# A change to a kernel

A Trainium2 kernel in raw Bass. Each change is traced through the code before it is run; then its result is given, and at the end why.

## The inputs

From the reference program:

~~~python
kernel_name = 'mk_flamingo_gated_d1_seqx_r4_f1fa02'
~~~

The reference program's inputs, by name, type and shape:

~~~text
x: float32 [4, 512, 512]
ctx_2048: float32 [4, 512, 512]
g_xattn: float32 [1]
g_ffn: float32 [1]
L0_xattn_ln_w: float32 [512]
L0_xattn_ln_b: float32 [512]
L0_xattn_wq: float32 [2048, 512]
L0_xattn_wq_scale: float32 []
L0_xattn_q_in_scale: float32 [512]
L0_xattn_wqx: float32 [2048, 512]
L0_xattn_wqx_scale: float32 []
L0_xattn_qx_in_scale: float32 [512]
L0_xattn_wk: float32 [1024, 512]
L0_xattn_wk_scale: float32 []
L0_xattn_k_in_scale: float32 [512]
L0_xattn_wv: float32 [1024, 512]
L0_xattn_wv_scale: float32 []
L0_xattn_v_in_scale: float32 [512]
L0_xattn_w_kv_x: float32 [2048, 512]
L0_xattn_qln_w: float32 [128]
L0_xattn_qln_b: float32 [128]
L0_xattn_kln_w: float32 [128]
L0_xattn_kln_b: float32 [128]
L0_xattn_qxln_w: float32 [128]
L0_xattn_qxln_b: float32 [128]
L0_xattn_kxln_w: float32 [128]
L0_xattn_kxln_b: float32 [128]
L0_xattn_wproj: float32 [512, 4096]
L0_xattn_proj_w_scale: float32 []
L0_xattn_proj_in_scale: float32 []
L0_xattn_proj_smooth: float32 [4096]
L0_ffn_w_gate_up: float32 [4096, 512]
L0_ffn_w_down: float32 [512, 2048]
~~~

## The kernel

This version passes the check below. Parts that the changes do not touch are left out, as marked.

~~~python
from contextlib import ExitStack
import concourse.bass as bass
from concourse import mybir
ALU = mybir.AluOpType
ACT = mybir.ActivationFunctionType
AX = mybir.AxisListType.X
F32 = mybir.dt.float32
F16 = mybir.dt.float16
# ... lines 9 to 15 stand in the diff
NT = NB * 4
NIT = NB * NG
SLOTS = 16
NSLOT = NIT * SLOTS
NHC = NIT * 4
VSCALE = 2.0 ** -11
XSCALE = 2.0 ** -14
# ... lines 23 to 39 stand in the diff
    "rstd": (10,),
    "norm": (13, 14, 15, 16),
    "turn": (20, 36, 52, 60),
# ... lines 43 to 51 stand in the diff
SPLIT = (23, 29)
COLS = [(0, 256, 0), (256, 512, 1), (512, 640, 2), (640, 768, 3)]
def tiles_at(n):
    it, j = divmod(n - GEMM_AT + 2 * SLOTS, SLOTS)
# ... lines 56 to 59 left out
        it, j = divmod(n - HEADS_AT[o] + SLOTS, SLOTS)
# ... lines 61 to 63 left out
def prep_at(n):
    out = []
    for kt in range(4):
        it, j = divmod(n - PREP_HI[kt] + 2 * SLOTS, SLOTS)
        if j == 0 and 0 < it < NG:
            out.append((it, kt))
    return out
def kv_at(n, what):
    it, j = divmod(n - KV_AT[what] + 2 * SLOTS, SLOTS)
    return [it] if j == 0 and 0 < it < NG else []
def x_steps(n, what):
    b, at = divmod(n, NG * SLOTS)
    if not 0 <= b < NB - 1:
        return []
    return [(b + 1, t) for t, when in enumerate(X_AT[what]) if when == at]
def out_at(n):
    hc, t = divmod(n - PVLAG, 4)
    return [hc] if 0 <= hc < NHC and t == 1 else []
# ... lines 82 to 86 left out
SUMS = [("sum", "wgu", j, j) for j in range(32)] + [("sum", "wd", j, 32 + j) for j in range(16)]
SPLITS = [("split", "wp", j, j) for j in range(32)]
JOBS = [t for i in range(16) for t in SUMS[3 * i:3 * i + 3] + SPLITS[2 * i:2 * i + 2]]
JOBS += [("scale", None, 0, 0)]
JOBS += [("tern", "wgu", j, j) for j in range(32)] + [("tern", "wd", j, 32 + j) for j in range(16)]
K0 = 5 * NG
# ... lines 93 to 104 stand in the diff
    store, summed = {}, {}
    def up(name, m):
        count[name] = count.get(name, 0) + (16 if name.startswith(("l_st", "raw")) else 1)
        value[name, m] = count[name]
    for k in range(K0):
        up(f"raw_ld{k % 2}", k)
    for m, (what, _, _, _) in enumerate(JOBS):
        i = (K0 + m) % 2
        before[m] = (store.get(i), summed.get(i))
        if what != "scale":
# ... lines 115 to 121 left out
        elif what == "split":
# ... lines 123 to 126 left out
JV, JB = job_tables()
def ring_tables():
    order = []
    for n in range(FIRST, PAST):
# ... lines 131 to 136 stand in the diff
BANK, OLDER = ring_tables()
def xy_value(b, kt, v):
# ... lines 139 to 145 left out
    def wait_ge(self, sem, value):
        if value > self.passed.get(sem, 0):
            self.passed[sem] = value
            self.e.wait_ge(self.sems[sem], value)
    def done(self, instruction):
        self.links += 1
        instruction.then_inc(self.sems[self.name], 1)
        self.e.wait_ge(self.sems[self.name], self.links)
SEMS = (
# ... lines 155 to 165 stand in the diff
    ws = nc.dram_tensor("ws", (NG, 128, 8192), F16, kind="Internal").ap()
    catd = nc.dram_tensor("catd", (NB, 128, 32, S), F16, kind="Internal").ap()
    wpld = nc.dram_tensor("wpld", (128, 32, 512), F16, kind="Internal").ap()
    wgt = nc.dram_tensor("wgt", (128, 32, 512), BF16, kind="Internal").ap()
    wdt = nc.dram_tensor("wdt", (128, 16, 512), BF16, kind="Internal").ap()
    with ExitStack() as top:
        psum = top.enter_context(nc.psum_tensor("psum", [128, 8, 512], F32))
        def sbt(stack, name, shape, dt):
# ... lines 174 to 180 stand in the diff
        ratio, rins = c("ratio", [128, 4, 4]), c("rins", [128, 4, 4])
        ysc, ybi = c("ysc", [128, 4, 4]), c("ybi", [128, 4, 4])
# ... lines 183 to 187 left out
        hr2 = c("hr2", [128, 4])
        aco = c("aco", [128, 32])
# ... lines 190 to 195 stand in the diff
        cmx, wmx = c("cmx", [128, 4, 2]), c("wmx", [128, 8, 2])
        cfa, wfa = c("cfa", [128, 4]), c("wfa", [128, 8])
        kfac = [c(f"kfac{i}", [128, 4]) for i in range(4)]
        cpt = c("cpt", [128, 4])
        lsum, flag = c("lsum", [128, 35]), c("flag", [128, 1], mybir.dt.int32)
        raw = [c(f"raw{i}", [128, 1024]) for i in range(2)]
# ... lines 202 to 209 left out
        xh = [a(f"xh{i}", [128, 4, 6, 128]) for i in range(2)]
        ast, bst = [a(f"ast{i}", [128, 2, 6]) for i in range(2)], [a(f"bst{i}", [128, 6]) for i in range(2)]
        ars, brs = [a(f"ars{i}", [128, 2, 4]) for i in range(2)], [a(f"brs{i}", [128, 2, 2]) for i in range(2)]
# ... lines 213 to 219 left out
        psm, prs = a("psm", [128, 8]), a("prs", [128, 8])
# ... lines 221 to 223 left out
        phase_b = ExitStack()
        bb = lambda name, shape, dt=F32: sbt(phase_b, name, shape, dt)
# ... lines 226 to 231 stand in the diff
        sl = [bb(f"sl{i}", [128, 512]) for i in range(2)]
        fo = [bb(f"fo{i}", [128, 512]) for i in range(2)]
        wpl = bb("wpl", [128, 32, 512], F16)
        wds = bb("wds", [128, 16, 512], BF16)
        hh = bb("hh", [128, 2048])
        hq = bb("hq", [128, 2048], BF16)
        hqt = [bb(f"hqt{i}", [128, 16, 128], BF16) for i in range(2)]
# ... lines 239 to 241 left out
        xr2 = [raw[i][:, 0:512] for i in range(2)]
        late_src = {"wgu": wgu, "wd": wd, "wp": wp}
        SB = lambda n: psum[:, n % 4, :]
        OB = psum[:, 4, :]
        PJ = psum[:, 0, :]
        TR = psum[:, 1, :].bitcast(BF16)
# ... lines 248 to 253 stand in the diff
            b, g = divmod(it, NG)
            return it, s, b, s // 2 * 16 + g * 2 + s % 2
# ... lines 256 to 258 left out
        def attention_over(q):
            for name, value in (("pv", NHC), ("o_q", NHC), ("lo", NSLOT), ("hi", NSLOT), ("exp", NSLOT),
                                ("vx_lo", NIT * 4), ("hd_lo", NIT * 6), ("a_n", NIT * 4), ("b_n", NIT * 4),
# ... lines 262 to 272 left out
        def sp_program(handle):
# ... lines 274 to 281 left out
            def load_raw(it, kt):
                k = it * 5 + kt
                q.wait_ge("w_dn", k - 1)
                src = wkv[it] if kt == 4 else w4[it][:, kt * 768:(kt + 1) * 768]
# ... lines 286 to 407 left out
        def pe_program(handle):
            q = Queue(handle, "pe_own", s)
            e = q.e
            def free_bank(use):
                if use in OLDER:
                    kind, i = OLDER[use]
                    if kind == "A":
                        q.wait_ge("a_n", i + 1)
                    elif kind == "B":
                        q.wait_ge("vx_lo", i + 1)
# ... lines 418 to 425 stand in the diff
                    free_bank(("X", 4 * b + kt))
                q.wait_ge("const", 96)
                for t in range(4):
                    q.wait_ge("x_n", 4 * b + t + 1)
                    ins = e.transpose(bank[:, t * 128:(t + 1) * 128], xt[:, t, kt * 128:(kt + 1) * 128], idf[:])
                ins.then_inc(s["x_tr"], 1)
            def gemm(it, tt, part):
# ... lines 433 to 449 left out
                bank = psum[:, BANK["A" if part < 2 else "B", n], :]
                ts = slice(tt * 128, (tt + 1) * 128)
                if part < 3:
                    for v, o0, c0, c1 in ([(0, 0, 0, 256)], [(1, 256, 256, 512)],
                                          [(2, 0, 512, 640), (3, 128, 640, 768)])[part]:
                        for kt in range(4):
                            for h in range(2):
                                ins = e.matmul(bank[:, o0:o0 + c1 - c0], xv[:, v, kt * 512 + tt * 128:kt * 512 + (tt + 1) * 128],
# ... lines 458 to 484 left out
            def pv(hc, t):
# ... lines 486 to 491 left out
                src, v = pt[hc % 2], vx[it % 3] if att else vs[it % 3]
                for k, (u, w) in enumerate(((0, 0), (0, 1), (1, 0))):
                    ins = e.matmul(OB, v[:, t, u, :], src[:, w, t, :], start=t == 0 and k == 0, stop=t == 3 and k == 2)
# ... lines 495 to 497 left out
            def project(T, k0, k1):
                u = T // 2
                rows = cat[u % 2][:, :, T % 2 * 128:(T % 2 + 1) * 128]
                if k0 == 0:
                    q.wait_ge(f"cat_ld{u % 2}", 16 * (u // 2 + 1))
                    q.wait_ge("x1", T)
                    if T == 0:
                        q.wait_ge("l_hi", JV["l_hi", LAST_SPLIT])
                        q.wait_ge("flag", 1)
                        flag_value.append(e.value_load(flag[0:1, 0:1], min_val=0, max_val=1))
# ... lines 508 to 511 left out
                with e.If(flag_value[0] != 0):
                    e.wait_ge(s["wpl_ld"], 16)
                    for kt in range(32):
# ... lines 515 to 520 stand in the diff
                    ins = e.transpose(TR[:, kt * 128:(kt + 1) * 128], h1b[:, kt * 128:(kt + 1) * 128], idb[:])
                ins.then_inc(s["h1_tr"], 1)
            def gate_up(T, k):
                n = T * 4 + k
                pa, pu = AB[n % 2]
                q.wait_ge("h1t", T + 1)
                q.wait_ge("wg_ld", 32)
                q.wait_ge("hh", n - 1)
                for dst, c0 in ((pa, k * 512), (pu, 2048 + k * 512)):
                    for kt in range(4):
                        ins = e.matmul(dst, h1t[T % 2][:, kt, :], wgs[:, kt, c0:c0 + 512], start=kt == 0, stop=kt == 3)
                ins.then_inc(s["gu"], 1)
            def turn_h2(T, half_):
                n = T * 2 + half_
                q.wait_ge("hq", n + 1)
                q.wait_ge("hqt", n)
                for k in range(8):
                    c0 = half_ * 1024 + k * 128
                    ins = e.transpose(TR2[:, k * 128:(k + 1) * 128], hq[:, c0:c0 + 128], idb[:])
                ins.then_inc(s["h2_tr"], 1)
            def down(T):
                q.wait_ge("hqt", T * 2 + 2)
                q.wait_ge("wd_ld", 16)
                q.wait_ge("fin", T)
                for k in range(16):
                    ins = e.matmul(DN, hqt[T % 2][:, k, :], wds[:, k, :], start=k == 0, stop=k == 15)
# ... lines 547 to 552 stand in the diff
                hc, t = divmod(n - PVLAG, 4)
                if 0 <= hc < NHC:
                    for u in PVS[t]:
                        pv(hc, u)
                for it, tt, half in tiles_at(n):
                    gemm(it, tt, 2 * half)
                    gemm(it, tt, 2 * half + 1)
                for it, o in heads_at(n):
# ... lines 561 to 566 stand in the diff
                    project(0, EARLY[k], EARLY[k + 1])
            for T in range(NT + 2):
                if T == 0:
                    project(T, 31, 32)
                elif T < NT:
# ... lines 572 to 584 left out
                if T == 0:
# ... lines 586 to 588 left out
                    q.wait_ge("a_n", NIT * 4)
                    q.wait_ge("b_n", NIT * 4)
# ... lines 591 to 593 left out
                if 0 < T < NT:
                    turn_h1(T)
# ... lines 596 to 603 stand in the diff
            def ctx_part(b, kt):
                q.wait_ge("ctx_ld", 16 * (b + 1))
                q.wait_ge("cxp", b)
                e.tensor_reduce(cpt[:, kt:kt + 1], xt[:, kt, :], AX, ALU.max,
                                apply_absolute_value=True).then_inc(s["cx_pt"], 1)
            def ctx_max(b):
# ... lines 610 to 616 stand in the diff
                                       ALU.mult, ALU.subtract).then_inc(s["cx_lo"], 1)
            def group_factors(it):
                b, g = divmod(it, NG)
                f = kfac[it % 4]
                q.wait_ge("cxf", b + 1)
                q.wait_ge("wxf", g + 1)
                q.wait_ge("b_rs", (it - 3) * 4)
                q.wait_ge("o_y", (it - 3) * 4)
                q.done(e.tensor_scalar(f[:, 0:1], cmx[:, b, 1:2], wmx[:, g, 1:2], 2.0 ** -20, ALU.mult, ALU.mult))
                q.done(e.reciprocal(f[:, 1:2], f[:, 0:1]))
                q.done(e.tensor_scalar(f[:, 1:2], f[:, 1:2], (EPS * D) ** 0.5, None, ALU.mult))
# ... lines 628 to 633 stand in the diff
                for c0, c1, v in COLS:
                    q.wait_ge("w_hi", (it * 4 + kt) * 4 + v + 1)
                    ins = e.scalar_tensor_tensor(wb[i][:, 1, kt, c0:c1], r[:, c0:c1], ratio[:, v, kt:kt + 1],
                                                 wb[i][:, 0, kt, c0:c1], ALU.mult, ALU.subtract)
                ins.then_inc(s["w_dn"], 1)
            def kv_part(it):
                k = it * 5 + 4
                q.wait_ge(f"raw_ld{k % 2}", JV[f"raw_ld{k % 2}", k])
# ... lines 642 to 648 stand in the diff
                e.scalar_tensor_tensor(wkvb[i][:, 1], raw[k % 2][:].rearrange("p (k n) -> p k n", k=4),
                                       wfa[:, it:it + 1], wkvb[i][:, 0], ALU.mult, ALU.subtract).then_inc(s["w_dn"], 1)
# ... lines 651 to 656 left out
            def x_norm(b, t):
                q.wait_ge("x_rs", b + 1)
                e.tensor_scalar(xt[:, t, :], xt[:, t, :], xmv[:, t, 0:1], xr[:, t, 3:4],
                                ALU.subtract, ALU.mult).then_inc(s["x_n"], 1)
# ... lines 661 to 666 left out
            def x_quant(b, k):
                part, step = divmod(k, 5)
                v, half_ = divmod(part, 2)
                src = xq[b % 2][:, v, half_ * 1024:(half_ + 1) * 1024]
# ... lines 671 to 685 left out
            def x_quant_first(v):
                q.wait_ge("xy", xy_value(0, 3, v))
                src = xq[0][:, v, :]
                tmp = pt[0][:, 0].rearrange("p t s -> p (t s)").bitcast(BF16)
                to_e4m3(src, tmp, src.bitcast(F16)).then_inc(s["x_q"], 1)
            def v_lo(it, tt):
                n, ix = it * 4 + tt, it % 3
                bank = psum[:, BANK["B", n], :]
# ... lines 694 to 698 left out
            def stats_a(it, tt):
# ... lines 700 to 702 left out
                bank = psum[:, BANK["A", n], :].rearrange("p (a h i) -> p a i h", a=2, h=2)
                e.bn_stats(ast[n % 2][:, 0, :], bank[:, 0])
                e.bn_stats(ast[n % 2][:, 1, :], bank[:, 1]).then_inc(s["a_st"], 1)
            def stats_b(it, tt):
# ... lines 707 to 709 left out
                bank = psum[:, BANK["B", n], :].rearrange("p (h i) -> p i h", h=2)
                e.bn_stats(bst[n % 2][:], bank[:, 0:128, :]).then_inc(s["b_st"], 1)
# ... lines 712 to 735 stand in the diff
                e.tensor_reduce(nmx[:, n % 8:n % 8 + 1], SB(n), AX, ALU.max, negate=True).then_inc(s["mx"], 1)
            def recip(n):
                k = slice(n % 8, n % 8 + 1)
                q.wait_ge("exp", n + 1)
                e.reciprocal(psm[:, k], psm[:, k]).then_inc(s["rc"], 1)
            def lo(n):
                k = n % 4
                q.wait_ge("hi", n + 1)
                e.scalar_tensor_tensor(pp[k][:, 1, :], SB(n), prs[:, n % 8:n % 8 + 1], pp[k][:, 0, :],
                                       ALU.mult, ALU.subtract).then_inc(s["lo"], 1)
            def out_step(pair, step):
# ... lines 747 to 749 left out
                if step == 0:
                    ins = e.tensor_scalar(y, y, 448.0, -448.0, ALU.min, ALU.max)
                elif step == 1:
                    q.wait_ge("o_q", 2 * pair)
                    ins = e.tensor_scalar(tmp.bitcast(U16), y.bitcast(U16), 0x7F80, None, ALU.bitwise_and)
                elif step == 2:
                    ins = e.tensor_scalar(tmp, tmp, 24.0, 0.375, ALU.mult, ALU.max)
                else:
                    ins = e.tensor_tensor(y, y, tmp, ALU.add)
                ins.then_inc(s["o_w"], 1)
            def job(m):
                what, src, j, _ = JOBS[m]
# ... lines 762 to 776 left out
                else:
                    q.wait_ge("l_hi", JV["l_hi", m])
                    if stored is not None:
                        q.wait_ge(f"l_st{i}", JV[f"l_st{i}", stored])
                        q.wait_ge("l_ab", JV["l_ab", summed])
                    e.tensor_tensor(o.bitcast(F16)[:, 0:512], f, wps[:, j, :], ALU.subtract).then_inc(s["l_lo"], 1)
            def weight_sums():
                q.wait_ge("l_sum", JV["l_sum", LAST_SUM])
                q.done(e.tensor_reduce(wsc[:, 0:1], wsum[:, 0:32], AX, ALU.add))
                e.tensor_reduce(wsc[:, 1:2], wsum[:, 32:48], AX, ALU.add).then_inc(s["l_r"], 1)
# ... lines 787 to 800 stand in the diff
                q.wait_ge(f"x2_ld{T % 2}", 16 * (T // 2 + 1))
                q.wait_ge("fin", T - 2)
                e.scalar_tensor_tensor(xx[:], PJ, cproj[:], xr2[T % 2], ALU.mult, ALU.add).then_inc(s["x1"], 1)
                q.wait_ge("x1", T + 1)
                q.done(e.bn_stats(fst[:], xx[:]))
                e.bn_aggr(fmv[:], fst[:]).then_inc(s["f_mv"], 1)
                q.wait_ge("f_rs", T + 1)
                q.done(e.tensor_scalar(h1[:], xx[:], fmv[:, 0:1], frs[:, 1:2], ALU.subtract, ALU.mult))
                q.done(e.tensor_reduce(m[:, 0:1], h1[:], AX, ALU.max, apply_absolute_value=True))
# ... lines 810 to 815 left out
                e.tensor_scalar(h1b[:], h1[:], MAGIC, 127.0, ALU.subtract, ALU.min).then_inc(s["h1b"], 1)
            def gate(T, k):
                n = T * 4 + k
                m, cols = am[T % 3], slice(k * 512, (k + 1) * 512)
# ... lines 820 to 829 left out
            def quant_h(T):
# ... lines 831 to 837 left out
                for half_ in range(2):
                    part = slice(half_ * 1024, (half_ + 1) * 1024)
                    e.tensor_scalar(hh[:, part], hh[:, part], m[:, 1:2], MAGIC, ALU.mult, ALU.add).then_inc(s["h2m"], 1)
                for half_ in range(2):
                    part = slice(half_ * 1024, (half_ + 1) * 1024)
                    q.wait_ge("h2m", 2 * T + half_ + 1)
                    q.wait_ge("h2_tr", (T - 1) * 2 + half_ + 1)
                    e.tensor_scalar(hq[:, part], hh[:, part], MAGIC, 127.0, ALU.subtract, ALU.min).then_inc(s["hq"], 1)
                e.tensor_scalar(m[:, 3:4], m[:, 2:3], tg[:, 1:2], None, ALU.mult).then_inc(s["m3"], 1)
            def finish(T):
                q.wait_ge("dn", T + 1)
                q.wait_ge("m3", T + 1)
                q.wait_ge(f"o_st{T % 2}", 16 * (T // 2))
                e.scalar_tensor_tensor(fo[T % 2][:], DN, am2[T % 3][:, 3:4], x1[T % 3][:],
                                       ALU.mult, ALU.add).then_inc(s["fin"], 1)
# ... lines 853 to 858 stand in the diff
            e.tensor_tensor(cproj[:], scal_s[:, 4:5], scal_s[:, 5:6], ALU.mult)
            e.tensor_reduce(ha[:], hln_s[:].rearrange("p a (b o) -> p (a b) o", o=1), AX, ALU.max,
                            apply_absolute_value=True).then_inc(s["pre_v"], 1)
# ... lines 862 to 869 stand in the diff
            hmv2 = hm[:].rearrange("p (a b) -> p a b", b=2)
            e.tensor_tensor(cv[:], scal_s[:, 0:4], rcm[:], ALU.mult)
            e.scalar_tensor_tensor(hm2[:], hmv2[:, :, 0], float(D) ** 0.5, hmv2[:, :, 1], ALU.mult, ALU.add)
# ... lines 873 to 882 left out
            for t in range(4):
                x_norm(0, t)
# ... lines 885 to 892 stand in the diff
            q.wait_ge("pre_f", 1)
# ... lines 894 to 912 stand in the diff
            for n in range(FIRST, PAST):
                ph, j = divmod(n, SLOTS)
                if 0 <= n - 1 < NSLOT:
                    recip(n - 1)
                if 0 <= n < NSLOT:
                    row_max(n)
                if 0 <= n - 2 < NSLOT:
                    lo(n - 2)
# ... lines 921 to 931 left out
                for k, step in enumerate(("clip", "field", "step", "add")):
                    for pair in pairs_at(n, OUT_AT[step]):
# ... lines 934 to 941 stand in the diff
                    kv_lo(it)
                if j == FACTORS_AT and 0 < ph + 2 < NIT:
                    group_factors(ph + 2)
                for b, t in x_steps(n, "stats"):
                    x_stats(b, t)
                for b, t in x_steps(n, "norm"):
                    x_norm(b, t)
                for b, k in x_steps(n, "quant"):
                    x_quant(b, k)
                for b, kt in x_steps(n, "bound"):
                    ctx_part(b, kt)
                for b, _ in x_steps(n, "cxp"):
                    ctx_max(b)
                for b, _ in x_steps(n, "cxf"):
# ... lines 956 to 972 stand in the diff
                if T >= 2:
                    finish(T - 2)
# ... lines 975 to 978 left out
        def act_program(handle):
# ... lines 980 to 988 left out
            def v_hi(it, tt):
                n, ix = it * 4 + tt, it % 3
                bank = psum[:, BANK["B", n], :]
# ... lines 992 to 994 left out
                e.activation(vx[ix][:, tt, 0, :], bank[:, 384:512], ACT.Copy, scale=XSCALE).then_inc(s["vh"], 1)
            def head_y(it, o):
# ... lines 997 to 1000 left out
                e.activation(y32[n % 2][:], psum[:, BANK["T", n], :], ACT.Identity, bias=hb[:, vec:vec + 1],
                             scale=hw[:, vec:vec + 1]).then_inc(s["y32"], 1)
            def exps(n):
                k = slice(n % 8, n % 8 + 1)
# ... lines 1005 to 1010 stand in the diff
                e.activation(pp[n % 4][:, 0, :], SB(n), ACT.Copy, scale=prs[:, n % 8:n % 8 + 1]).then_inc(s["hi"], 1)
            def o_out(hc):
                it, k, _, ft = out_place(hc)
                q.wait_ge("pv", hc + 1)
                q.wait_ge(f"cat_st{hc // 2 % 3}", 16 * (hc // 6))
                f = kfac[it % 4][:, k:k + 1] if k >= 2 else aco[:, ft:ft + 1]
                q.wait_ge("gf", it + 1)
                e.activation(cy[hc // 2 % 3][:, hc % 2 * 512:(hc % 2 + 1) * 512], OB, ACT.Copy,
                             scale=f).then_inc(s["o_y"], 1)
            def job(m):
                what, _, j, col = JOBS[m]
                i = (K0 + m) % 2
                f, o = raw[i][:, 0:512], raw[i][:, 512:1024]
                if what == "sum":
                    q.wait_ge(f"raw_ld{i}", JV[f"raw_ld{i}", K0 + m])
                    e.activation(f, f, ACT.Abs, accum_out=wsum[:, col:col + 1]).then_inc(s["l_sum"], 1)
                elif what == "split":
                    q.wait_ge("l_lo", JV["l_lo", m])
                    e.activation(f, o.bitcast(F16)[:, 0:512], ACT.Abs, accum_out=lsum[:, j:j + 1]).then_inc(s["l_ab"], 1)
            q.wait_ge("const", 96)
            e.activation(tg[:], scal_s[:, 6:8], ACT.Tanh).then_inc(s["pre_a"], 1)
            for v in range(4):
                for kt in range(4):
# ... lines 1034 to 1043 stand in the diff
                for it, o in heads_at(n - 1):
                    head_y(it, o)
                for b, kt in x_steps(n - 1, "turn"):
                    x_turned(b, kt, 0)
                    x_turned(b, kt, 1)
# ... lines 1049 to 1056 stand in the diff
            def copy_h1(T):
                q.wait_ge("h1_tr", T + 1)
                q.wait_ge("gu", (T - 2) * 4 + 4)
                e.activation(h1t[T % 2][:].rearrange("p k t -> p (k t)"), TR[:, 0:512], ACT.Copy).then_inc(s["h1t"], 1)
            def silu(T, k):
                n = T * 4 + k
                q.wait_ge("gu", n + 1)
                q.wait_ge("hh", n - 1)
                e.activation(sl[n % 2][:], AB[n % 2][0], ACT.Silu, scale=am[T % 3][:, 2:3]).then_inc(s["sl"], 1)
            def copy_h2(T, half_):
                n = T * 2 + half_
                q.wait_ge("h2_tr", n + 1)
# ... lines 1069 to 1082 left out
                if 0 < T < NT:
                    copy_h1(T)
# ... lines 1085 to 1093 stand in the diff
                e.tensor_scalar(ctxh[:, 0, kt, :], xt[:, kt, :], cfa[:, b:b + 1], 1.0,
                                ALU.mult, ALU.mult).then_inc(s["cx_hi"], 1)
            def prep_w(it, kt):
                k, i = it * 5 + kt, it % 2
                r = raw[k % 2]
                q.wait_ge(f"raw_ld{k % 2}", JV[f"raw_ld{k % 2}", k])
# ... lines 1100 to 1105 stand in the diff
            def kv_hi(it):
                k, i = it * 5 + 4, it % 2
# ... lines 1108 to 1113 stand in the diff
                v, m = xmv[:, :, 1], mhalf[:, 0:4]
                r = [xr[:, :, k] for k in range(4)]
                q.wait_ge("x_mv", 4 * b + 4)
                q.wait_ge("pre_h", 1)
                q.wait_ge("x_n", 4 * b)
                q.done(e.tensor_scalar(r[0], v, 1.0, EPS, ALU.mult, ALU.add))
# ... lines 1120 to 1150 left out
            def head_lo(it, o):
                j, n = HEAD_ORDER[o], it * 6 + o
# ... lines 1153 to 1164 stand in the diff
                q.wait_ge("o_w", hc // 2 * 4 + 4)
                e.tensor_tensor(y.bitcast(F16), y, tmp, ALU.subtract).then_inc(s["o_q"], 1)
            def job(m):
                what, _, j, _ = JOBS[m]
                i = (K0 + m) % 2
                if what == "split":
                    q.wait_ge(f"raw_ld{i}", JV[f"raw_ld{i}", K0 + m])
                    e.tensor_scalar(wps[:, j, :], raw[i][:, 0:512], 1.0, 1.0, ALU.mult, ALU.mult).then_inc(s["l_hi"], 1)
            q.wait_ge("pre_v", 1)
            q.done(e.partition_all_reduce(rcm[:], cm[:], 128, RMAX))
            e.partition_all_reduce(hm[:], ha[:], 128, RMAX).then_inc(s["pre_p"], 1)
            x_rstd(0)
            q.wait_ge("pre_r", 1)
# ... lines 1178 to 1191 stand in the diff
                    else:
                        rstd_b(it, tt)
# ... lines 1194 to 1196 left out
                for k in range(2):
                    for pair in pairs_at(n, OUT_AT["sub"][k]):
# ... lines 1199 to 1222 stand in the diff
                q.done(e.tensor_scalar(frs[:, 0:1], fmv[:, 1:2], 1.0, EPS, ALU.mult, ALU.add))
                e.tensor_tensor(frs[:, 1:2], frs[:, 0:1], mhalf[:, 0:1], ALU.pow).then_inc(s["f_rs"], 1)
# ... lines 1225 to 1272 left out
~~~

## The check

Each version is built for the chip and then run in the instruction-level simulator with its race detector on. The run must end, and the outputs must be finite and agree with the reference within bounds. A version can fail by a data race, a semaphore race, a deadlock, NaN or inf, wrong values, a read of memory that it has not written, or a refusal by the build. The simulator fills memory that was never written with NaN and refuses most reads of bytes that still belong to an earlier tile.

## Change 1, to the kernel above

~~~diff
--- before.py
+++ after.py
@@ -9,7 +9,6 @@
 BF16 = mybir.dt.bfloat16
 U16 = mybir.dt.uint16
 RMAX = bass.bass_isa.ReduceOp.max
-RADD = bass.bass_isa.ReduceOp.add
 EPS = 1e-5
 MAGIC = 12582912.0
 NB, S, DM, D, NG = 4, 512, 512, 128, 8
@@ -23,17 +22,19 @@
 PSCALE = 2.0 ** 11
 HEAD_VEC = [0, 0, 1, 1, 2, 3]
 HEAD_ORDER = [4, 0, 1, 5, 2, 3]
-FIRST, PAST = -26, NSLOT + 20
+FIRST, PAST = -28, NSLOT + 20
 PVLAG = 9
 PVS = ((0, 1), (2, 3), (), ())
 GEMM_AT = 7
 TILES = ((0, 0), (0, 1), (1, 0), (1, 1), (2, 0), (2, 1), (3, 0), (3, 1))
 HEADS_AT = (9, 12, 14, 16, 18, 22)
 FACTORS_AT = 7
-PREP_HI = (-8, -5, -2, 1)
-KV_AT = {"part": 3, "whole": 4, "fac": 6, "hi": 6, "lo": 7}
+PREP_HI = (-10, -6, -4, -1)
+KV_AT = {"part": 2, "spread": 3, "whole": 4, "fac": 5, "hi": 5, "lo": 6}
 OUT_AT = {"clip": 17, "field": 18, "step": 19, "add": 20, "sub": (21, 23), "store": 26}
-JOBS_FROM = 92
+JOBS_FROM, TERN_FROM = 92, 309
+SCALE_AT = {"sum": 303, "whole": 308, "fac": 310}
+FLAG_AT = {"sum": 306, "whole": 324, "fac": 326}
 X_AT = {
     "load": (1,),
     "stats": (4, 6, 8, 10),
@@ -43,9 +44,10 @@
     "ctx": (62,),
     "quant": tuple(range(62, 102)),
     "bound": (70, 72, 74, 76),
-    "cxp": (78,),
-    "cxw": (79,),
-    "cxf": (82,),
+    "cxp": (82,),
+    "cxs": (83,),
+    "cxw": (84,),
+    "cxf": (86,),
     "parts": (102, 102, 103, 103),
 }
 EARLY = (0, 8, 16, 24, 31)
@@ -93,12 +95,12 @@
 LAST_SPLIT = max(m for m, job in enumerate(JOBS) if job[0] == "split")
 LAST_SUM = max(m for m, job in enumerate(JOBS) if job[0] == "sum")
 def job_slots():
-    at = {JOBS_FROM + m * 8 // 3: m for m in range(len(JOBS))}
+    scale = JOBS.index(("scale", None, 0, 0))
+    at = {JOBS_FROM + m * 8 // 3: m for m in range(scale)}
+    at.update({TERN_FROM + (m - scale) * 8 // 3: m for m in range(scale, len(JOBS))})
     at[JOBS_FROM - 4] = -1
     return at
 JOB_AT = job_slots()
-SCALE_AT = [n for n, m in JOB_AT.items() if m >= 0 and JOBS[m][0] == "scale"][0]
-FLAG_AT = [n for n, m in JOB_AT.items() if m == LAST_SPLIT][0] + 4
 def job_tables():
     value, before = {}, {}
     count = {}
@@ -131,6 +133,8 @@
         order += [("AB"[half], it * 4 + tt) for it, tt, half in tiles_at(n)]
         order += [("T", it * 6 + o) for it, o in heads_at(n)]
         order += [("X", 4 * b + kt) for b, kt in x_steps(n, "turn")]
+        order += [("W", it) for it in kv_at(n, "whole")] + [("C", b) for b, _ in x_steps(n, "cxw")]
+        order += [("S", 0)] * (n == SCALE_AT["whole"]) + [("F", 0)] * (n == FLAG_AT["whole"])
     bank = {use: 5 + i % 3 for i, use in enumerate(order)}
     older = {use: order[i - 3] for i, use in enumerate(order) if i >= 3}
     return bank, older
@@ -155,11 +159,11 @@
     "const x_ld ctx_ld w_ld0 w_ld1 raw_ld0 raw_ld1 w_st0 w_st1 cat_st0 cat_st1 cat_st2 l_st0 l_st1 "
     "wg_ld wd_ld wpl_ld cat_ld0 cat_ld1 x2_ld0 x2_ld1 o_st0 o_st1 "
     "pre_v pre_p pre_a pre_h pre_r pre_f pre_w const_ready x_mv x_rs x_n x_tr xy x_w x_q "
-    "cx_pt cxp cxw cxf cx_hi cx_lo wxp wxw wxf wx_hi w_hi w_dn gf "
+    "cx_pt cxp cxs cxw cxf cx_hi cx_lo wxp wxs wxw wxf wx_hi wm wc w_hi w_dn gf "
     "ga gb vh vx_lo a_st b_st a_rs b_rs a_n b_n hd_tr y32 hd_hi hd_lo "
     "scores mx exp rc sc hi lo tr0 tr1 tr2 tr3 pv o_y o_w o_q "
     "l_sum l_r l_ar l_sc l_t2 l_hi l_lo l_ab l_fr l_fa flag "
-    "pj x1 f_mv f_rs h1b h1_tr h1t gu sl hh hx h2m hq m3 h2_tr hqt dn fin "
+    "id_b pj x1 f_mv f_rs h1b h1_tr h1t gu sl hh hx h2m hq m3 h2_tr hqt dn fin "
     "pe_own dve_own act_own pool_own sp_own"
 ).split()
 def flamingo(nc, x, ctx, w4, wkv, lnp, insc, hln, smooth, scal, wp, wgu, wd, ident, out):
@@ -174,7 +178,7 @@
             return stack.enter_context(nc.sbuf_tensor(name, shape, dt))
         c = lambda name, shape, dt=F32: sbt(top, name, shape, dt)
         idf = c("idf", [128, 128])
-        idb = c("idb", [128, 128], BF16)
+        ones, spread = c("ones", [128, 128]), c("spread", [128, 2, 128])
         lnp_s, insc_s, hln_s = c("lnp_s", [128, 8]), c("insc_s", [128, 4, 4]), c("hln_s", [128, 4, 2])
         smo_s, scal_s = c("smo_s", [128, 32]), c("scal_s", [128, 8])
         cm, rcm = c("cm", [128, 4]), c("rcm", [128, 4])
@@ -190,6 +194,7 @@
         tg, cproj = c("tg", [128, 2]), c("cproj", [128, 1])
         wsum = c("wsum", [128, 48])
         wsc = c("wsc", [128, 8])
+        wmean = c("wmean", [128, 2, 5])
         wbt = c("wbt", [128, 2, 8192], F16)
         xqt = c("xqt", [128, 2, 4, 2048], BF16)
         wps = c("wps", [128, 32, 512], F16)
@@ -226,6 +231,7 @@
         x1 = [bb(f"x1_{i}", [128, 512]) for i in range(3)]
         h1 = bb("h1", [128, 512])
         h1b = bb("h1b", [128, 512], BF16)
+        idb = bb("idb", [128, 128], BF16)
         h1t = [bb(f"h1t{i}", [128, 4, 128], BF16) for i in range(2)]
         fst, fmv, frs = bb("fst", [128, 6]), bb("fmv", [128, 2]), bb("frs", [128, 8])
         am, am2 = [bb(f"am{i}", [128, 4]) for i in range(3)], [bb(f"am2_{i}", [128, 8]) for i in range(3)]
@@ -248,6 +254,8 @@
         DN = psum[:, 2, :]
         AB = [(psum[:, 3, :], psum[:, 4, :]), (psum[:, 5, :], psum[:, 6, :])]
         TR2 = psum[:, 7, :].bitcast(BF16)
+        WBANK = lambda it: psum[:, BANK["W", it] if it else 4, 0:128]
+        CBANK = lambda b: psum[:, BANK["C", b] if b else 4, 128:256]
         XBANK = lambda b, kt: psum[:, BANK["X", 4 * b + kt], :] if b > 0 else psum[:, kt, :]
         def out_place(hc):
             it, s = divmod(hc, 4)
@@ -418,8 +426,35 @@
                         q.wait_ge("b_n", i + 1)
                     elif kind == "T":
                         q.wait_ge("y32", i + 1)
+                    elif kind == "X":
+                        q.wait_ge("xy", 4 * i + 4)
+                    elif kind == "W":
+                        q.wait_ge("wxf", i + 1)
+                    elif kind == "C":
+                        q.wait_ge("cxf", i + 1)
                     else:
-                        q.wait_ge("xy", 4 * i + 4)
+                        q.wait_ge("l_sc" if kind == "S" else "flag", 1)
+            def w_whole(it):
+                if it:
+                    free_bank(("W", it))
+                q.wait_ge("wxs", it + 1)
+                e.matmul(WBANK(it), ones[:], spread[:, 0, :], start=True, stop=True).then_inc(s["wxw"], 1)
+            def c_whole(b):
+                if b:
+                    free_bank(("C", b))
+                else:
+                    q.wait_ge("wxf", 1)
+                q.wait_ge("cxs", b + 1)
+                e.matmul(CBANK(b), ones[:], spread[:, 1, :], start=True, stop=True).then_inc(s["cxw"], 1)
+            def scale_whole():
+                free_bank(("S", 0))
+                q.wait_ge("l_r", 1)
+                e.matmul(psum[:, BANK["S", 0], 0:2], ones[:], wsc[:, 0:2], start=True, stop=True).then_inc(s["l_ar"], 1)
+            def flag_whole():
+                free_bank(("F", 0))
+                q.wait_ge("l_fr", 1)
+                e.matmul(psum[:, BANK["F", 0], 0:1], ones[:], lsum[:, 32:33], start=True,
+                         stop=True).then_inc(s["l_fa"], 1)
             def x_turn(b, kt):
                 bank = XBANK(b, kt)
                 if b > 0:
@@ -515,6 +550,7 @@
                         e.matmul(PJ, rows[:, kt, :], wpl[:, kt, :], start=False, stop=False)
                 e.matmul(PJ, rows[:, 31, :], wps[:, 31, :], start=False, stop=True).then_inc(s["pj"], 1)
             def turn_h1(T):
+                q.wait_ge("id_b", 1)
                 q.wait_ge("h1b", T + 1)
                 q.wait_ge("h1t", T)
                 for kt in range(4):
@@ -547,6 +583,8 @@
                 ins.then_inc(s["dn"], 1)
             for kt in range(4):
                 x_turn(0, kt)
+            w_whole(0)
+            c_whole(0)
             for n in range(FIRST, PAST):
                 if 0 <= n < NSLOT:
                     scores(n)
@@ -561,6 +599,14 @@
                     head(it, o)
                 for b, kt in x_steps(n, "turn"):
                     x_turn(b, kt)
+                for it in kv_at(n, "whole"):
+                    w_whole(it)
+                for b, _ in x_steps(n, "cxw"):
+                    c_whole(b)
+                if n == SCALE_AT["whole"]:
+                    scale_whole()
+                if n == FLAG_AT["whole"]:
+                    flag_whole()
                 k = n - NSLOT - 2
                 if 0 <= k < len(EARLY) - 1:
                     q.wait_ge("lo", NSLOT)
@@ -596,8 +642,9 @@
         def dve_program(handle):
             q = Queue(handle, "dve_own", s)
             e = q.e
-            def factor(whole, fac, kind, n):
+            def factor(bank, whole, fac, kind, n):
                 q.wait_ge(kind + "w", n + 1)
+                q.done(e.tensor_reduce(whole, bank, AX, ALU.max))
                 q.done(e.tensor_scalar(whole, whole, 1e-30, None, ALU.max))
                 q.done(e.reciprocal(fac, whole))
                 e.tensor_scalar(fac, fac, 1024.0, None, ALU.mult).then_inc(s[kind + "f"], 1)
@@ -610,7 +657,7 @@
                 q.wait_ge("cx_pt", 4 * b + 4)
                 e.tensor_reduce(cmx[:, b, 0:1], cpt[:], AX, ALU.max, apply_absolute_value=True).then_inc(s["cxp"], 1)
             def ctx_factor(b):
-                factor(cmx[:, b, 1:2], cfa[:, b:b + 1], "cx", b)
+                factor(CBANK(b), cmx[:, b, 1:2], cfa[:, b:b + 1], "cx", b)
             def ctx_lo(b, kt):
                 q.wait_ge("cx_hi", 4 * b + kt + 1)
                 e.scalar_tensor_tensor(ctxh[:, 1, kt, :], xt[:, kt, :], cfa[:, b:b + 1], ctxh[:, 0, kt, :],
@@ -628,6 +675,15 @@
                 e.tensor_tensor(eps6[it % 4][:, 5:6], f[:, 1:2], f[:, 1:2], ALU.mult)
                 e.tensor_scalar(f[:, 2:4], aco[:, 16 + 2 * g:18 + 2 * g], f[:, 0:1], 8.0,
                                 ALU.mult, ALU.mult).then_inc(s["gf"], 1)
+            def head_means(it, kt):
+                k = it * 5 + kt
+                r, h = raw[k % 2], 4 if kt == 4 else 5
+                src = r[:].rearrange("p (k n) -> p k n", k=4)[:, :, 0:128] if kt == 4 else \
+                    r[:, 0:640].rearrange("p (k n) -> p k n", k=5)
+                q.wait_ge(f"raw_ld{k % 2}", JV[f"raw_ld{k % 2}", k])
+                q.wait_ge("wc", k - 1)
+                q.done(e.tensor_reduce(wmean[:, k % 2, 0:h], src, AX, ALU.add))
+                e.tensor_scalar(wmean[:, k % 2, 0:h], wmean[:, k % 2, 0:h], 1.0 / D, None, ALU.mult).then_inc(s["wm"], 1)
             def prep_w(it, kt):
                 k, i = it * 5 + kt, it % 2
                 r = raw[k % 2]
@@ -642,7 +698,7 @@
                 e.tensor_reduce(wmx[:, it, 0:1], raw[k % 2][:], AX, ALU.max,
                                 apply_absolute_value=True).then_inc(s["wxp"], 1)
             def kv_factor(it):
-                factor(wmx[:, it, 1:2], wfa[:, it:it + 1], "wx", it)
+                factor(WBANK(it), wmx[:, it, 1:2], wfa[:, it:it + 1], "wx", it)
             def kv_lo(it):
                 k, i = it * 5 + 4, it % 2
                 q.wait_ge("wx_hi", it + 1)
@@ -712,24 +768,19 @@
             def norm_a(it, tt):
                 n = it * 4 + tt
                 q.wait_ge("a_rs", n + 1)
-                q.wait_ge("a_st", n + 1)
                 q.wait_ge("hd_tr", (it - 1) * 6)
-                for j in range(4):
-                    mean = ast[n % 2][:, j // 2, j % 2 * 3 + 1:j % 2 * 3 + 2]
-                    ins = e.tensor_scalar(xh[it % 2][:, tt, j, :], psum[:, BANK["A", n], j * 128:(j + 1) * 128],
-                                          mean, ars[n % 2][:, 1, j:j + 1], ALU.subtract, ALU.mult)
-                ins.then_inc(s["a_n"], 1)
+                e.tensor_tensor(xh[it % 2][:, tt, 0:4, :], psum[:, BANK["A", n], :].rearrange("p (h i) -> p h i", h=4),
+                                ars[n % 2][:, 1, :].unsqueeze(2).broadcast_to([128, 4, 128]),
+                                ALU.mult).then_inc(s["a_n"], 1)
             def norm_b(it, tt):
                 n = it * 4 + tt
                 q.wait_ge("vh", n + 1)
                 q.wait_ge("b_rs", n + 1)
-                q.wait_ge("b_st", n + 1)
                 q.wait_ge("hd_tr", (it - 1) * 6)
-                for j in range(2):
-                    ins = e.tensor_scalar(xh[it % 2][:, tt, 4 + j, :], psum[:, BANK["B", n], j * 256:j * 256 + 128],
-                                          bst[n % 2][:, j * 3 + 1:j * 3 + 2], brs[n % 2][:, 1, j:j + 1],
-                                          ALU.subtract, ALU.mult)
-                ins.then_inc(s["b_n"], 1)
+                e.tensor_tensor(xh[it % 2][:, tt, 4:6, :],
+                                psum[:, BANK["B", n], :].rearrange("p (h i) -> p h i", h=2)[:, :, 0:128],
+                                brs[n % 2][:, 1, :].unsqueeze(2).broadcast_to([128, 2, 128]),
+                                ALU.mult).then_inc(s["b_n"], 1)
             def row_max(n):
                 q.wait_ge("scores", n + 1)
                 q.wait_ge("exp", n - 7)
@@ -787,14 +838,14 @@
             def weight_scales():
                 q.wait_ge("l_ar", 1)
                 for k, size in ((4, 4096 * 512), (5, 2048 * 512)):
-                    q.done(e.tensor_scalar(wsc[:, k:k + 1], wsc[:, k - 2:k - 1], 1.0 / size, EPS, ALU.mult, ALU.max))
+                    q.done(e.tensor_scalar(wsc[:, k:k + 1], psum[:, BANK["S", 0], k - 4:k - 3], 1.0 / size, EPS, ALU.mult, ALU.max))
                 e.reciprocal(wsc[:, 6:8], wsc[:, 4:6]).then_inc(s["l_sc"], 1)
             def low_sum():
                 q.wait_ge("l_ab", JV["l_ab", LAST_SPLIT])
                 e.tensor_reduce(lsum[:, 32:33], lsum[:, 0:32], AX, ALU.add).then_inc(s["l_fr"], 1)
             def low_flag():
                 q.wait_ge("l_fa", 1)
-                e.tensor_scalar(flag[:], lsum[:, 33:34], 0.0, None, ALU.not_equal).then_inc(s["flag"], 1)
+                e.tensor_scalar(flag[:], psum[:, BANK["F", 0], 0:1], 0.0, None, ALU.not_equal).then_inc(s["flag"], 1)
             def residual(T):
                 xx, m = x1[T % 3], am[T % 3]
                 q.wait_ge("pj", T + 1)
@@ -853,6 +904,7 @@
             q.wait_ge("const", 96)
             e.memset(mhalf[:], -0.5)
             e.memset(root[:], 0.5)
+            e.memset(ones[:], 1.0)
             e.tensor_reduce(cm[:], insc_s[:], AX, ALU.max, apply_absolute_value=True)
             e.reciprocal(rins[:], insc_s[:])
             e.reciprocal(aco[:], smo_s[:])
@@ -862,8 +914,8 @@
             q.wait_ge("pre_v", 1)
             for v in range(4):
                 e.tensor_tensor(ysc[:, v, :], rins[:, v, :], lnp_s[:, 0:4], ALU.mult)
-                e.tensor_tensor(ybi[:, v, :], rins[:, v, :], lnp_s[:, 4:8], ALU.mult)
-            e.tensor_copy(idb[:], idf[:]).then_inc(s["pre_h"], 1)
+                ins = e.tensor_tensor(ybi[:, v, :], rins[:, v, :], lnp_s[:, 4:8], ALU.mult)
+            ins.then_inc(s["pre_h"], 1)
             for t in range(4):
                 x_stats(0, t)
             q.wait_ge("pre_p", 1)
@@ -885,8 +937,9 @@
             q.wait_ge("const_ready", 1)
             e.tensor_tensor(hr2[:, 0:2], hf[:, 0:2], hm2[:, 2:4], ALU.mult)
             e.tensor_tensor(hr2[:, 2:4], hf[:, 2:4], hm2[:, 0:2], ALU.mult).then_inc(s["pre_r"], 1)
-            prep_w(0, 0)
-            prep_w(0, 1)
+            for kt in range(4):
+                head_means(0, kt)
+                prep_w(0, kt)
             for col, v in ((0, 0), (1, 0), (2, 1), (3, 1), (4, 2)):
                 for i in range(4):
                     e.tensor_scalar(eps6[i][:, col:col + 1], cv2[:, v:v + 1], EPS * D, None, ALU.mult)
@@ -894,19 +947,18 @@
             q.done(e.tensor_scalar(hf[:], hf[:], float(D) ** -0.25, None, ALU.mult))
             e.scalar_tensor_tensor(hw[:], hln_s[:, :, 0], float(D) ** 0.5, hf[:], ALU.mult, ALU.mult)
             e.tensor_tensor(hb[:], hln_s[:, :, 1], hf[:], ALU.mult).then_inc(s["pre_w"], 1)
-            x_quant_first(0)
-            prep_w(0, 2)
-            prep_w(0, 3)
-            x_quant_first(1)
-            x_quant_first(2)
             kv_part(0)
-            kv_factor(0)
-            kv_lo(0)
-            x_quant_first(3)
+            head_means(0, 4)
             for kt in range(4):
                 ctx_part(0, kt)
             ctx_max(0)
+            x_quant_first(0)
+            x_quant_first(1)
+            kv_factor(0)
             ctx_factor(0)
+            x_quant_first(2)
+            kv_lo(0)
+            x_quant_first(3)
             for kt in range(4):
                 ctx_lo(0, kt)
             group_factors(0)
@@ -934,8 +986,11 @@
                         out_step(pair, k)
                 for it, kt in prep_at(n - 1):
                     prep_w(it, kt)
+                for it, kt in prep_at(n + 1):
+                    head_means(it, kt)
                 for it in kv_at(n, "part"):
                     kv_part(it)
+                    head_means(it, 4)
                 for it in kv_at(n, "fac"):
                     kv_factor(it)
                 for it in kv_at(n, "lo"):
@@ -956,17 +1011,18 @@
                     ctx_factor(b)
                 for b, kt in x_steps(n - 1, "parts"):
                     ctx_lo(b, kt)
-                if n == SCALE_AT:
+                if n == SCALE_AT["sum"]:
                     weight_sums()
-                if n == SCALE_AT + 3:
+                if n == SCALE_AT["fac"]:
                     weight_scales()
-                if n == FLAG_AT:
+                if n == FLAG_AT["sum"]:
                     low_sum()
-                if n == FLAG_AT + 3:
+                if n == FLAG_AT["fac"]:
                     low_flag()
                 if JOB_AT.get(n - 1, -1) >= 0:
                     job(JOB_AT[n - 1])
             weights_over(q)
+            e.tensor_copy(idb[:], idf[:]).then_inc(s["id_b"], 1)
             for T in range(NT + 2):
                 if T < NT:
                     residual(T)
@@ -1005,6 +1061,11 @@
                 q.wait_ge("mx", n + 1)
                 q.wait_ge("sc", n - 7)
                 e.activation(SB(n), SB(n), ACT.Exp, bias=nmx[:, k], accum_out=psm[:, k]).then_inc(s["exp"], 1)
+            def scale(n):
+                k = slice(n % 8, n % 8 + 1)
+                q.wait_ge("rc", n + 1)
+                q.wait_ge("lo", n - 7)
+                e.activation(prs[:, k], psm[:, k], ACT.Copy, scale=PSCALE).then_inc(s["sc"], 1)
             def hi(n):
                 q.wait_ge("sc", n + 1)
                 q.wait_ge(f"tr{n % 4}", 16 * (n // 4))
@@ -1034,10 +1095,14 @@
                     x_turned(0, kt, v)
             q.wait_ge("pre_w", 1)
             for n in range(FIRST, PAST):
+                if 0 <= n - 1 < NSLOT:
+                    scale(n - 1)
                 if 0 <= n < NSLOT:
                     exps(n)
                 if 0 <= n - 1 < NSLOT:
                     hi(n - 1)
+                for hc in out_at(n):
+                    o_out(hc)
                 for it, tt, half in tiles_at(n - 1):
                     if half == 1:
                         v_hi(it, tt)
@@ -1049,8 +1114,6 @@
                 for b, kt in x_steps(n - 2, "turn"):
                     x_turned(b, kt, 2)
                     x_turned(b, kt, 3)
-                for hc in out_at(n - 1):
-                    o_out(hc)
                 if JOB_AT.get(n - 2, -1) >= 0:
                     job(JOB_AT[n - 2])
             weights_over(q)
@@ -1085,9 +1148,23 @@
         def pool_program(handle):
             q = Queue(handle, "pool_own", s)
             e = q.e
-            def whole_max(part, whole, kind, n):
-                q.wait_ge(kind + "p", n + 1)
-                e.partition_all_reduce(whole, part, 128, RMAX).then_inc(s[kind + "w"], 1)
+            def w_spread(it):
+                q.wait_ge("wxp", it + 1)
+                q.wait_ge("wxw", it)
+                e.tensor_scalar(spread[:, 0, :], idf[:], wmx[:, it, 0:1], 1.0, ALU.mult, ALU.mult).then_inc(s["wxs"], 1)
+            def c_spread(b):
+                q.wait_ge("cxp", b + 1)
+                q.wait_ge("cxw", b)
+                e.tensor_scalar(spread[:, 1, :], idf[:], cmx[:, b, 0:1], 1.0, ALU.mult, ALU.mult).then_inc(s["cxs"], 1)
+            def center(it, kt):
+                k = it * 5 + kt
+                r, h = raw[k % 2], 4 if kt == 4 else 5
+                cols = r[:].rearrange("p (k n) -> p k n", k=4)[:, :, 0:128] if kt == 4 else \
+                    r[:, 0:640].rearrange("p (k n) -> p k n", k=5)
+                q.wait_ge("wm", k + 1)
+                e.tensor_tensor(cols, cols, wmean[:, k % 2, 0:h].unsqueeze(2).broadcast_to([128, h, 128]),
+                                ALU.subtract).then_inc(s["wc"], 1)
+                q.wait_ge("wc", k + 1)
             def ctx_hi(b, kt):
                 q.wait_ge("cxf", b + 1)
                 q.wait_ge("gb", b * NG * 4)
@@ -1100,6 +1177,7 @@
                 q.wait_ge("gb", (it - 1) * 4)
                 q.wait_ge(f"w_st{i}", 16 * (it // 2))
                 q.wait_ge("const_ready", 1)
+                center(it, kt)
                 for c0, c1, v in COLS:
                     e.tensor_scalar(wb[i][:, 0, kt, c0:c1], r[:, c0:c1], ratio[:, v, kt:kt + 1], 1.0,
                                     ALU.mult, ALU.mult).then_inc(s["w_hi"], 1)
@@ -1108,6 +1186,7 @@
                 q.wait_ge("wxf", it + 1)
                 q.wait_ge("gb", (it - 1) * 4)
                 q.wait_ge(f"w_st{i}", 16 * (it // 2))
+                center(it, 4)
                 e.tensor_scalar(wkvb[i][:, 0], raw[k % 2][:].rearrange("p (k n) -> p k n", k=4), wfa[:, it:it + 1], 1.0,
                                 ALU.mult, ALU.mult).then_inc(s["wx_hi"], 1)
             def x_rstd(b):
@@ -1153,12 +1232,6 @@
                 q.wait_ge("hd_hi", n + 1)
                 e.tensor_tensor(qk[it % 2][:, j, 1, :], y32[n % 2][:], qk[it % 2][:, j, 0, :],
                                 ALU.subtract).then_inc(s["hd_lo"], 1)
-            def scale(n):
-                k = slice(n % 8, n % 8 + 1)
-                q.wait_ge("rc", n + 1)
-                q.wait_ge("hi", n - 7)
-                q.wait_ge("lo", n - 7)
-                e.tensor_scalar(prs[:, k], psm[:, k], PSCALE, 1.0, ALU.mult, ALU.mult).then_inc(s["sc"], 1)
             def out_sub(hc):
                 half_ = slice(hc % 2 * 512, (hc % 2 + 1) * 512)
                 y, tmp = cy[hc // 2 % 3][:, half_], cc[:, half_]
@@ -1178,14 +1251,12 @@
             e.tensor_tensor(hf[:], hr2[:], root[:], ALU.pow).then_inc(s["pre_f"], 1)
             for kt in range(4):
                 prep_w(0, kt)
-            whole_max(wmx[:, 0, 0:1], wmx[:, 0, 1:2], "wx", 0)
+            w_spread(0)
+            c_spread(0)
             kv_hi(0)
-            whole_max(cmx[:, 0, 0:1], cmx[:, 0, 1:2], "cx", 0)
             for kt in range(4):
                 ctx_hi(0, kt)
             for n in range(FIRST, PAST):
-                if 0 <= n - 1 < NSLOT:
-                    scale(n - 1)
                 for it, tt, half in tiles_at(n - 1):
                     if half == 0:
                         rstd_a(it, tt)
@@ -1199,24 +1270,18 @@
                         out_sub(2 * pair + k)
                 for it, kt in prep_at(n):
                     prep_w(it, kt)
-                for it in kv_at(n, "whole"):
-                    whole_max(wmx[:, it, 0:1], wmx[:, it, 1:2], "wx", it)
+                for it in kv_at(n, "spread"):
+                    w_spread(it)
                 for it in kv_at(n, "hi"):
                     kv_hi(it)
                 for b, _ in x_steps(n, "rstd"):
                     x_rstd(b)
-                for b, _ in x_steps(n, "cxw"):
-                    whole_max(cmx[:, b, 0:1], cmx[:, b, 1:2], "cx", b)
+                for b, _ in x_steps(n, "cxs"):
+                    c_spread(b)
                 for b, kt in x_steps(n, "parts"):
                     ctx_hi(b, kt)
                 if JOB_AT.get(n, -1) >= 0:
                     job(JOB_AT[n])
-                if n == SCALE_AT + 1:
-                    q.wait_ge("l_r", 1)
-                    e.partition_all_reduce(wsc[:, 2:4], wsc[:, 0:2], 128, RADD).then_inc(s["l_ar"], 1)
-                if n == FLAG_AT + 1:
-                    q.wait_ge("l_fr", 1)
-                    e.partition_all_reduce(lsum[:, 33:34], lsum[:, 32:33], 128, RADD).then_inc(s["l_fa"], 1)
             weights_over(q)
             for T in range(NT):
                 q.wait_ge("f_mv", T + 1)
~~~

### Trace

1. Hunks in order.
- RADD goes. FIRST becomes -28; PREP_HI, KV_AT, SCALE_AT, FLAG_AT and X_AT move; TERN_FROM is new.
- `job_slots` splits in two. `ring_tables` gains uses W, C, S, F on banks 5 to 7.
- SEMS gains cxs, wxs, wm, wc, id_b.
- SBUF: `ones` 512 B, `spread` 1024 B, `wmean` 40 B; `idb` moves to phase B.
- PE: `w_whole`, `c_whole`, `scale_whole`, `flag_whole`, new `free_bank` arms, `turn_h1` waits id_b.
- DVE: `factor` reduces a PSUM bank; `head_means` is added; `norm_a` and `norm_b` only multiply; startup is reordered; `idb` is written after `weights_over`.
- ACT: `scale` arrives, `o_out` is one slot earlier.
- Pool: `w_spread` and `c_spread` replace `whole_max`, and `center` is added; the `wsc` and `lsum` all-reduces and `scale` leave.

2. Does the matmul give a whole-partition max? `spread[:, 0, :]` is idf times wmx, a diagonal of per-partition maxima. `ones.T @ spread` puts value c in column c of every row, and the AX max reduces 128 columns to one. For `wsc[:, 0:2]` and `lsum[:, 32:33]` the same ones matrix gives the sum. All operands are fp32, outputs are 512, 8 and 4 bytes in one bank, each with start=True. Only PE writes those outputs and only DVE reads them; Pool touches only SBUF. Legal.

3. Who writes `ones` before PE reads it? The DVE memset precedes pre_v. `w_whole` waits wxs, which Pool raises after wxp, a later DVE increment. `spread` reuse: `w_spread(it)` waits `wxw >= it`, so the previous matmul has read it; `c_spread` waits cxw likewise. The two use different halves.

4. Bank 4 at startup: W(0) writes columns 0:128 and C(0) writes 128:256 of the same bank. Could PE write C while DVE reads W? `q.wait_ge("wxf", 1)` in `c_whole(0)` puts it after the DVE reduction, itself ended by `q.done`. The first `pv` into OB needs transposed output of DVE `lo`, far later in DVE order than `ctx_factor(0)`.

5. Ring order against PE order. The table adds tiles, T, X, W, C, S, F per n; the PE loop issues gemm, head, x_turn, w_whole, c_whole, scale, flag. They match. Trips:
- n=-12: W(1) follows seven tiles of it=0 (-25 to -13), so its older use is an earlier tile, the one at -17.
- n=20: X(4) and W(3). T22 waits xy, completed by ACT at slot 22; A23 waits wxf 4, from DVE at slot 21.
- n=84: W(7) and C(1). T86 has older W (fac at 85), A87 has older C (cxf at 86).
- n=308: X and S. T310 has older X, A311 has older S, with l_sc raised at 310.
- n=324: F; A327 waits flag, raised at 326.
No PE wait needs a later slot.

6. Job timing. LAST_SUM is m=77, slot 92+205=297, ACT at 299; the sums reduce at 303. LAST_SPLIT is m=79, slot 302, l_ab from ACT at 304; `low_sum` is at 306. The scale entry m=80 is at 309 and the first tern m=81 at 311, DVE at 312, after 310. The last, m=128, is at 437, below 512. Keys do not collide. In `weight_scales`, k=4,5 read bank columns 0 and 1: right.

7. `raw` protocol. Relative to it*16-32, head_means run at -11, -7, -5, -2, +2; Pool centres at -10, -6, -4, -1, +5; DVE lo parts at -9, -5, -3, 0, +6. Is k order kept for wm and wc? Yes, since the next it starts at +5, and its `prep_w` on Pool follows at +6. Load k needs `w_dn >= k-1`: kt=2 needs the lo part at -9, kt=3 the one at -5 (before its mean at -2), kt=4 the one at -3. `wmean` slot k%2: `wc >= k-1` means centre k-2 is finished. it=1, kt=0 falls at n=-27, inside FIRST=-28. The SP load schedule is left out, so its offsets cannot be checked.

8. Can `center` overwrite what DVE still reads? It waits `wm >= k+1`, and DVE's earlier `kv_part` read of that buffer precedes that increment. Afterwards Pool waits `wc`, then raises w_hi or wx_hi, and DVE's lo part waits on those. Every reader of the centred bytes is ordered.

9. Is the algebra right? Columns 0:640 hold five heads, and 640:768 is V, untouched. For kv the four 256-wide rows have K in 0:128, matching bank B columns 256:384 in `norm_b`. Each COLS group has one ratio per input row across a head, so centring commutes with scaling. wfa comes from the uncentred max: centred values reach at most 2*1024 in fp16, finite. Row means being zero makes the output head mean zero up to the hi/lo split, so dropping the subtraction changes little. Later batches reuse the weights stored from the same centred buffers.

10. Norm shapes: `ars[:, 1, :]` is [128,4], broadcast to [128,4,128]; `brs` gives [128,2,128]. One input is PSUM, the other SBUF, a legal pair. The removed a_st and b_st waits protected means no longer read; the a_rs and b_rs waits remain.

11. `scale` on ACT. It waits `rc`, from DVE at the same iteration's first instruction, which needs only exp of the previous slot. Overwriting prs slot n%8: the old hi wait is gone, but `lo >= n-7` means lo(n-8) finished, and that waited on hi(n-8). `hi` waits `sc >= n+1` even on its own engine; the Trainium skill's Vector page warns of stale reads for a statistic used as the next scale (its warning covers a ScalarE accumulator output).

12. `o_out` at n instead of n-1. Its pv units are PVS[1]=(2,3), issued by PE at the same n after scores(n). Those need slots up to n-7, so no circle with ACT. The cat_st wait for pair p-3 is met at 8p+2, before 10+8p.

13. Startup. DVE alternates head_means and prep_w, Pool matches with four prep_w; loads follow w_dn. Then kv_part, head_means(0,4), ctx_max; Pool spreads both; PE does W(0), DVE raises wxf, PE does C(0), DVE raises cxf, and Pool goes on to kv_hi and ctx_hi. No cycle. ACT's wait on pre_w blocks none of Pool's prep_w.

14. `idb` in phase B takes 256 B over phase A memory. It is written after `weights_over(q)`, whose body is left out; the printed attention_over names cover pv, o_q, lo, hi, exp, vx_lo, hd_lo, a_n and b_n. `turn_h1` waits id_b before PE reads, and `turn_h2` follows in PE order. Residual's phase B writes also wait on pj, which the copy does not, so this rests partly on unseen lines. The space total cannot be formed; growth is about 1.3 KB.

15. Weighing: no fault follows from printed lines. The riskiest new access is Pool's in-place `center` of `raw`, closed by `q.wait_ge("wm", k + 1)` before and by the w_hi waits after. Residual doubts are the SP offsets, the space and the early idb write. The forecast is a pass.

Verdict before the run: it passes the check (chance of passing: 75 in 100).

### Result

The version passed the check. It also gave the right result on a Trainium2 chip.

## Why change 1 passed

A near version deadlocked:

~~~text
DeadlockException: Deadlock detected!
simulate(): machine quiescent with 64 timeline(s) still parked — deadlock:
  core 0 I-16610: parked on SemWait { wait: SyncWait { sync_type: semaphore, id: 152, ant_name: Some("s_w_hi"), wait_mode: sem_ge_imm, wait_value: Some(17), wait_reg: None }, receive_overhead_ns: 7 }
  core 0 I-24529: parked on SemWait { wait: SyncWait { sync_type: semaphore, id: 160, ant_name: Some("s_b_st"), wait_mode: sem_ge_imm, wait_value: Some(1), wait_reg: None }, receive_overhead_ns: 8 }
[cut]
~~~

From that version to this one:

~~~diff
--- before.py
+++ after.py
@@ -23,5 +23,5 @@
 HEAD_VEC = [0, 0, 1, 1, 2, 3]
 HEAD_ORDER = [4, 0, 1, 5, 2, 3]
-FIRST, PAST = -26, NSLOT + 20
+FIRST, PAST = -28, NSLOT + 20
 PVLAG = 9
 PVS = ((0, 1), (2, 3), (), ())
~~~

The change moves weight preparation earlier and puts a mean in front of each centring. This could most easily have broken at the first loop slot. `PREP_HI` starts at -10, so Pool runs `prep_w(1, 0)` at n = -26. DVE runs `head_means` through `prep_at(n + 1)`, so it needs n = -27. `FIRST, PAST = -28, NSLOT + 20` includes that slot.

With -26, `head_means(1, 0)` is never emitted. Startup gives five `wm` increments, while `center(1, 0)` has k = 5 and waits for `wm` 6. DVE cannot supply the sixth. At n = -25 it enters `prep_w(1, 0)`, whose wait is (1*4+0)*4+0+1 = 17 on `w_hi`, the value in the message. Startup gave 16, and Pool never reaches the 17th. The next mean, for kt = 1, stands at n = -23, behind that wait.

`s_b_st` at 1 is likely downstream: DVE, which raises it in `stats_b`, is stopped first. Its waiting line is not printed. The message does not print the `wm` wait, so that half comes from the code. The deciding rule, also from the code, is that the loop must start at or before the earliest n any look-ahead call needs.

The trace in hindsight. The forecast was right. Step 7 decided it: "it=1, kt=0 falls at n=-27, inside FIRST=-28" names the slot the near version drops, though the trace did not follow what its loss would do. Recounted, the offsets of step 7 and the job slots of step 6 hold. Steps 7 (SP loads), 12 (`pairs_at`) and 14 (`weights_over`, space) rested partly on left-out lines. The pass settles that the build finds space and that the check sees no race or deadlock there. The correct chip result is evidence only for that run and does not prove the early `idb` write ordered in general.

To carry over. When a software-pipelined loop moves work earlier or adds a call that looks ahead with n + 1, compute the smallest n at which each engine must issue its first item and compare it with the loop's start. A skipped producer leaves its semaphore one short.
